# Cross-attention with residual normalisation, then a routed mixture of experts

A Trainium2 kernel in raw Bass, and a series of changes to it. Each change is traced through the code, then its result is given.

The kernel runs in passes over DRAM scratch tensors: projections, attention with clipped exponentials, an output pass with normalisation and top-8 routing, and an experts pass. Each pass opens one block in which each engine that it uses has its own instruction stream, and semaphore counts order the streams. Float32 operands are split into a high float32r part by the scalar engine and a low remainder by the vector engine, and, except for the attention scores, each product of two split operands is three accumulated matmuls. In `output_pass` the sync engine loads context and residual tiles into two slots each, and the scalar and vector engines exchange `mv_ready` and `std_ready` for each normalisation. In `experts_pass` the sync engine loads weights and routing records, the pool queue gathers token rows and adds the results to `acc`, and weight pieces for the next expert are split during the current expert's first tile.

## The inputs

The reference program's inputs, by name, type and shape:

~~~text
x: float32 [4, 1024, 1024]
ctx_2048: float32 [4, 1024, 1024]
mask_BxS2_ik0: int32 [4, 1024]
L0_xattn_Wq: float32 [1024, 1024]
L0_xattn_bq: float32 [1024]
L0_xattn_Wk: float32 [1024, 1024]
L0_xattn_bk: float32 [1024]
L0_xattn_Wv: float32 [1024, 1024]
L0_xattn_bv: float32 [1024]
L0_xattn_Wo: float32 [1024, 1024]
L0_xattn_bo: float32 [1024]
L0_xattn_ln_gamma: float32 [1024]
L0_xattn_ln_beta: float32 [1024]
L0_xattn_residual_scale: float32 []
L0_ffn_gate_weight: float32 [64, 1024]
L0_ffn_w_gate: float32 [64, 1024, 384]
L0_ffn_w_up: float32 [64, 1024, 384]
L0_ffn_w_down: float32 [64, 384, 1024]
~~~

## The kernel

This version passes the check below. Parts that the changes do not touch are left out, as marked.

~~~python
from contextlib import ExitStack
import math
import numpy as np
import concourse.bass as bass
from concourse import mybir
F32, F32R = mybir.dt.float32, mybir.dt.float32r
I32, U32 = mybir.dt.int32, mybir.dt.uint32
ALU, ACT, AX = mybir.AluOpType, mybir.ActivationFunctionType, mybir.AxisListType
P = 128
HD = 64
HALF = 512
TOPK = 8
REGION = 4096
EPS = 1e-5
CLIP = 50.0
RES_SCALE_MAX = 0.3
BIG = 3.0e38
class Scope:
    def __init__(self, nc, stack, name):
        self.nc, self.stack, self.name, self.sems = nc, stack, name, []
        stack.callback(self.clear)
    def sb(self, name, shape, dt=F32):
        return self.stack.enter_context(self.nc.sbuf_tensor(f"{self.name}_{name}", shape, dt))
    def ps(self, name, shape, dt=F32):
        return self.stack.enter_context(self.nc.psum_tensor(f"{self.name}_ps_{name}", shape, dt))
    def sem(self, name):
        self.sems.append(self.nc.alloc_semaphore(f"{self.name}_{name}"))
        return self.sems[-1]
    def clear(self):
        self.nc.clear_and_free_semaphores(self.sems)
        self.nc.all_engine_barrier()
def f32(ap):
    return ap.bitcast(F32)
def row_broadcast(dram_row, n):
    return dram_row.broadcast_to([P, n])
def projection_pass(nc, kind, actT, wT, bias, out, x=None, xnT=None):
    H, T = actT.shape
    C = H // P
    NB = T // HALF
    G = C if kind != "v" else (HALF // P) * (H // HALF)
    BANKS = 4
    S = out.shape[-1] if kind != "v" else None
    NH = H // HD
    RAW = 3
    LN = HALF // P if x is not None else 0
    HV = H // HALF
    with ExitStack() as st:
# ... lines 48 to 79 left out
        STORES = 1 if kind == "v" else 4
        act_v = actT.rearrange("(c p) t -> p c t", p=P)
        def ln_before(t, j):
            return LN * t + max(j - 1, 0)
        with nc.Block() as block:
            @block.gpsimd
            def _(pool):
# ... lines 87 to 91 left out
                if kind == "v":
                    pool.dma_start(bias_sb[:], row_broadcast(bias, H)).then_inc(bias_in, 16)
                else:
                    pool.dma_start(bias_sb[:], bias).then_inc(bias_in, 16)
                def load(t, b):
                    pool.dma_start(a_raw[:, b], act_v[:, :, bass.ds(t * HALF, HALF)]).then_inc(a_in[b], 16)
# ... lines 98 to 104 left out
            def _(sp):
                for c in range(C):
                    if c >= RAW:
                        sp.wait_ge(w_lo_done, c - RAW + 1)
                    sp.dma_start(w_raw[:, c % RAW], wT[c * P:(c + 1) * P, :]).then_inc(w_in[c % RAW], 16)
                def load_x(t, j):
                    sp.dma_start(xin[:, j % 2], x[bass.ds((LN * t + j) * P, P), :]).then_inc(x_in[j % 2], 16)
                def layernorm(t, g, last):
                    j = g // 2
                    if g % 2:
                        sp.wait_ge(xT_done, LN * t + j + 1)
                        sp.sem_inc(sp_passed, 1)
                        sp.dma_start(xnT_v[:, :, bass.ds((LN * t + j) * P, P)], xT[:, j % 2]).then_inc(xT_stored[j % 2], 16)
                    elif not last or j + 2 < LN:
                        sp.wait_ge(xn_done, LN * t + j + 1)
                        load_x(t, j + 2)
# ... lines 121 to 123 left out
                def store(i, last):
                    for b in range(2):
                        for g in range(G):
# ... lines 127 to 140 left out
                            for hh in range(2):
                                for k, tile in enumerate((o_hi, o_lo)):
# ... lines 143 to 145 left out
                                    else:
                                        dst = out[bass.ds(bh + hh, 1), k, :, t0:t0 + HALF].rearrange("o d t -> (o d) t")
                                    sp.dma_start(dst, f32(tile[hh * HD:(hh + 1) * HD, q])).then_inc(stored[q], 16)
                        if LN:
                            layernorm(2 * i + b, G - 1, last and b == 1)
# ... lines 151 to 158 left out
            def _(act):
                def split(t, b, n):
                    act.wait_ge(a_in[b], 16 * (n + 1))
                    if not (isinstance(t, int) and t < 2):
                        act.wait_ge(product_done, (t - 1) * G)
                    nc.scalar.copy(a_hi[:, b], a_raw[:, b]).then_inc(a_hi_done, 1)
                def evacuate(t, b):
                    for g in range(G):
# ... lines 167 to 171 left out
                        else:
                            act.wait_ge(product_done, n + 1)
                            nc.scalar.activation(o_hi[:, q], acc[:, g % BANKS], ACT.Identity,
                                                 bias=bias_sb[:, g:g + 1]).then_inc(o_hi_done, 1)
                        if LN and g % 2 == 0:
                            act.wait_ge(mv_done, LN * t + g // 2 + 1)
                            b_x = g // 2 % 2
                            nc.scalar.activation(std[:, b_x], mv[:, b_x, 1:2], ACT.Sqrt, bias=eps[:]).then_inc(std_done, 1)
                        if LN and g % 2:
                            j = g // 2
# ... lines 182 to 201 left out
            def _(dve):
                def split(t, b):
                    dve.wait_ge(a_hi_done, t + 1)
                    nc.vector.tensor_tensor(a_lo[:, b], a_raw[:, b], f32(a_hi[:, b]), ALU.subtract).then_inc(a_lo_done, 1)
# ... lines 206 to 223 left out
                def layernorm(t, j):
# ... lines 225 to 229 left out
                    dve.sem_inc(stats_passed, 1)
                    nc.vector.bn_aggr(mv[:, b], stats[:, b]).then_inc(mv_done, 1)
                    dve.wait_ge(std_done, n + 1)
                    nc.vector.reciprocal(rstd[:, b], std[:, b]).then_inc(rstd_done, 1)
                    dve.wait_ge(rstd_done, n + 1)
                    dve.wait_ge(t_done, ln_before(t, j))
                    nc.vector.tensor_scalar(xn[:, b], xin[:, b], mv[:, b, 0:1], rstd[:, b],
                                            ALU.subtract, ALU.mult).then_inc(xn_done, 1)
                for c in range(C):
                    dve.wait_ge(w_hi_done, c + 1)
                    nc.vector.tensor_tensor(w_lo[:, c], w_raw[:, c % RAW], f32(w_hi[:, c]), ALU.subtract).then_inc(w_lo_done, 1)
                    if c == 1:
                        split(0, 0)
                if LN:
                    nc.vector.memset(eps[:], EPS).then_inc(eps_ready, 1)
                dve.wait_ge(bias_in, 16)
                with dve.Fori(0, NB // 2 - 1) as i:
# ... lines 247 to 254 left out
            def _(pe):
                def tiles(t, b, first):
                    pe.wait_ge(a_lo_done, t + 1)
                    for g in range(G):
                        if not first or g >= BANKS:
                            pe.wait_ge(o_lo_done, t * G + g - BANKS + 1)
                        for c in range(C):
                            if first and g == 0:
                                pe.wait_ge(w_lo_done, c + 1)
                            if kind == "v":
                                r, half = g // (H // HALF), g % (H // HALF)
# ... lines 266 to 289 left out
def attention_pass(nc, kst, qst, vst, mask, ctxst, sums, B, S):
    NHB = kst.shape[0]
    NH, C, HV = NHB // B, S // P, S // HALF
    NPAIR = NHB // 2
    with ExitStack() as st:
# ... lines 295 to 310 left out
        U = 2 * C
        AHEAD = 3
        vst_v = vst.rearrange("(b c p) h d -> b p c h d", b=B, p=P)
        def stationary(b, c, k):
            return v[:, b, c, 2 * k * HD:2 * (k + 1) * HD]
        with nc.Block() as block:
# ... lines 317 to 353 left out
            def pairs(eng, body):
                n = NH // 2
                body(0, 0, 0, True)
                for bt in range(B):
                    first = 0 if bt else 1
                    if n - 1 > first:
                        with eng.Fori(first, n - 1) as i:
                            body(bt * n + i, bt, bt, False)
                    body(bt * n + n - 1, bt, bt + 1 if bt < B - 1 else None, False)
# ... lines 363 to 392 left out
                def body(pair, bt, next_bt, first):
                    for u in range(U):
                        if u + AHEAD < U:
                            scores(pair, u + AHEAD)
                        elif next_bt is not None:
                            scores(pair + 1, u + AHEAD - U)
                        values(pair, u, first)
# ... lines 400 to 402 left out
                def exponential(n, u):
                    act.wait_ge(scores_done, n + 1)
                    if not (isinstance(n, int) and n < 2):
                        act.wait_ge(clip_done, n - 1)
                    nc.scalar.activation(e32[:, u % 2], sc[:, u % 2], ACT.Exp, scale=1.0 / math.sqrt(HD)).then_inc(exp_done, 1)
                def high(n, u):
                    act.wait_ge(clip_done, n + 1)
                    if not (isinstance(n, int) and n < 2):
                        act.wait_ge(values_done, n - 1)
                    nc.scalar.copy(p_hi[:, u % 2], p32[:, u % 2]).then_inc(hi_done, 1)
                exponential(0, 0)
                def body(pair, bt, next_bt, first):
                    for u in range(U):
                        n = pair * U + u
                        if u < U - 1 or next_bt is not None:
                            exponential(n + 1, u + 1)
                        high(n, u)
                pairs(act, body)
            @block.vector
            def _(dve):
                def clip(n, u, bt):
                    dve.wait_ge(exp_done, n + 1)
                    if not (isinstance(n, int) and n < 2):
                        dve.wait_ge(lo_done, n - 1)
                    nc.vector.tensor_scalar(p32[:, u % 2], e32[:, u % 2], math.exp(-CLIP), upper[:, bt, u % C:u % C + 1],
                                            ALU.max, ALU.min).then_inc(clip_done, 1)
                def low(n, u):
                    dve.wait_ge(hi_done, n + 1)
                    nc.vector.tensor_tensor(p_lo[:, u % 2], p32[:, u % 2], f32(p_hi[:, u % 2]), ALU.subtract).then_inc(lo_done, 1)
                def context(pair, b):
                    dve.wait_ge(values_done, (2 * pair + b + 1) * C)
                    dve.wait_ge(stored[b], 32 * pair)
                    nc.vector.tensor_copy(c32[:, b], o[:, b]).then_inc(c_done, 1)
# ... lines 436 to 444 left out
                dve.wait_ge(m_done, 2)
                nc.vector.tensor_scalar(upper[:], m32[:], math.exp(-CLIP), None, ALU.max).then_inc(upper_ready, 1)
                dve.wait_ge(upper_ready, 1)
                clip(0, 0, 0)
                def body(pair, bt, next_bt, first):
                    for u in range(U):
                        n = pair * U + u
                        if u + 1 < U:
                            clip(n + 1, u + 1, bt)
                        elif next_bt is not None:
                            clip(n + 1, 0, next_bt)
                        low(n, u)
                        if u == 2 and not first:
                            context(pair - 1, 1)
                        if u == C + 2:
                            context(pair, 0)
# ... lines 461 to 472 left out
            def _(sp):
                sp.dma_start(t[:], src).then_inc(loaded, 16)
                sp.wait_ge(inverted, 1)
                sp.dma_start(dst, r[:]).then_inc(stored, 16)
                sp.wait_ge(stored, 16)
            @block.vector
            def _(dve):
                dve.wait_ge(loaded, 16)
                nc.vector.reciprocal(r[:], t[:]).then_inc(inverted, 1)
def directory(E):
    n_at, base_at, last_at, row_at = 0, E, 2 * E, 2 * E + 1
    return n_at, base_at, last_at, row_at
def table_regions(E):
    return E + 4
def output_pass(nc, ctxst, rsums, woT, bo, gamma, beta, rscale, x, gateT, acc, h2st, table, dirst):
    H, T = ctxst.shape
    C, NT, E, HV = H // P, T // P, gateT.shape[1], H // HALF
    NCOL = 3
    n_at, base_at, last_at, row_at = directory(E)
    with ExitStack() as st:
# ... lines 493 to 501 left out
        bo_hi, bo_lo = s.sb("bo_hi", [1, H], F32R), s.sb("bo_lo", [1, H], F32R)
        rs_raw, rs_sb, eps = s.sb("rs_raw", [P, 1]), s.sb("rs", [P, 1]), s.sb("eps", [P, 1])
        ident, ones, before = s.sb("ident", [P, P]), s.sb("ones", [P, P]), s.sb("before", [P, P])
        ones_row = s.sb("ones_row", [1, P], F32R)
        stats, mv, std, rstd = s.sb("stats", [P, 2, HV, 6]), s.sb("mv", [P, 2, 2]), s.sb("std", [P, 2, 1]), s.sb("rstd", [P, 2, 1])
        logits, top, top_i, top_f, diff = s.sb("logits", [P, E]), s.sb("top", [P, TOPK]), s.sb("top_i", [P, TOPK], U32), s.sb("top_f", [P, TOPK]), s.sb("diff", [P, TOPK])
        e8, esum, rsum, iota_e, rowbase = s.sb("e8", [P, TOPK]), s.sb("esum", [P, 1]), s.sb("rsum", [P, 1]), s.sb("iota_e", [P, E]), s.sb("rowbase", [P, E])
# ... lines 509 to 511 left out
        row_e, record = s.sb("row_e", [P, E]), s.sb("record", [P, 2, TOPK, 2])
        fill, zeros = s.sb("fill", [P, P, 2]), s.sb("zeros", [P, H])
        tile_id, cmp, started = s.sb("tile_id", [P, NCOL]), s.sb("cmp", [P, NCOL, E]), s.sb("started", [P, NCOL])
        first_of, row_f, row_i = s.sb("first_of", [P, NCOL]), s.sb("row_f", [P, NCOL]), s.sb("row_i", [P, NCOL], I32)
        cnt, tiles_i, tiles_f, upto, base = s.sb("cnt", [P, E]), s.sb("tiles_i", [P, E], I32), s.sb("tiles_f", [P, E]), s.sb("upto", [P, E]), s.sb("base", [P, E])
        dir_sb = s.sb("dir", [1, row_at + 1], I32)
        o = s.ps("o", [P, 2, H])
        tps, lps, pps = s.ps("tps", [P, C, P]), s.ps("lps", [P, HALF]), s.ps("pps", [P, HALF])
        w_in = [s.sem(f"w_in{i}") for i in range(4)]
        c_in, x_in = [s.sem(f"c_in{i}") for i in range(2)], [s.sem(f"x_in{i}") for i in range(2)]
        consts_in, small_in, set_up, filled = s.sem("consts_in"), s.sem("small_in"), s.sem("set_up"), s.sem("filled")
        masks_ready, rs_ready, bo_ready, fill_ready = s.sem("masks_ready"), s.sem("rs_ready"), s.sem("bo_ready"), s.sem("fill_ready")
        w_hi_done, w_lo_done = s.sem("w_hi_done"), s.sem("w_lo_done")
        cn_done, c_hi_done, c_lo_done, gemm_done, d_done = s.sem("cn_done"), s.sem("c_hi_done"), s.sem("c_lo_done"), s.sem("gemm_done"), s.sem("d_done")
        norm_step, mv_ready, std_ready, x1_done, h2_done = s.sem("norm_step"), s.sem("mv_ready"), s.sem("std_ready"), s.sem("x1_done"), s.sem("h2_done")
        t_done, h2T_done, logits_done, diff_done, e8_done = s.sem("t_done"), s.sem("h2T_done"), s.sem("logits_done"), s.sem("diff_done"), s.sem("e8_done")
        route_step, mask_done, record_done, pos_done, slot_step, slot_done = s.sem("route_step"), s.sem("mask_done"), s.sem("record_done"), s.sem("pos_done"), s.sem("slot_step"), s.sem("slot_done")
        stored, scattered = [s.sem(f"stored{i}") for i in range(2)], [s.sem(f"scattered{i}") for i in range(2)]
        pool_passed, dve_passed = s.sem("pool_passed"), s.sem("dve_passed")
        seen_ready, seen_done = s.sem("seen_ready"), s.sem("seen_done")
        count_done, dir_step, dir_done, dir_stored = s.sem("count_done"), s.sem("dir_step"), s.sem("dir_done"), s.sem("dir_stored")
        ctx_v = ctxst.rearrange("(c p) t -> p c t", p=P)
        r_v = rsums.rearrange("(c k) t -> k c t", k=2)
        REGIONS = table_regions(E)
        FILLS = REGIONS * REGION // (P * P)
        CONSTS = 3
        def known(v):
            return isinstance(v, int)
        def tiles(eng, body):
            body(0, 0, 0, True, True, False, False, False)
            body(1, 1, 0, True, True, True, False, False)
# ... lines 543 to 548 left out
            body(NT - 2, 0, n - 1, True, True, True, True, True)
            body(NT - 1, 1, n - 1, True, False, True, True, True)
            body(NT, 0, n, False, False, True, True, True)
            body(NT + 1, 1, n, False, False, False, True, True)
            body(NT + 2, 0, n + 1, False, False, False, False, True)
        with nc.Block() as block:
            @block.sync
            def _(sp):
                def load_context(i, b):
                    sp.dma_start(c_raw[:, b], ctx_v[:, :, bass.ds(i * P, P)]).then_inc(c_in[b], 16)
                    for k in range(2):
                        src = r_v[k, :, bass.ds(i * P, P)].partition_broadcast(HD)
                        sp.dma_start(r_t[k * HD:(k + 1) * HD, b], src).then_inc(c_in[b], 16)
                def load_x(i, b):
                    sp.dma_start(x_t[:, b], x[bass.ds(i * P, P), :]).then_inc(x_in[b], 16)
                for b in range(2):
                    load_context(b, b)
                    load_x(b, b)
                for c in range(C):
                    if c >= 4:
                        sp.wait_ge(w_lo_done, c - 3)
                    sp.dma_start(w_raw[:, c % 4], woT[c * P:(c + 1) * P, :]).then_inc(w_in[c % 4], 16)
                sp.wait_ge(cn_done, 1)
                load_context(2, 0)
                def body(i, b, more_context, more):
                    if more_context:
                        sp.wait_ge(cn_done, i + 2)
                        load_context(i + 3, 1 - b)
                    sp.wait_ge(x1_done, i + 1)
                    if more:
                        load_x(i + 2, b)
                    sp.dma_start(acc[bass.ds(i * P, P), :], x1[:, b]).then_inc(stored[b], 16)
                    sp.wait_ge(h2_done, i + 1)
                    sp.dma_start(h2st[bass.ds(i * P, P), :], h2[:, b]).then_inc(stored[b], 16)
                with sp.Fori(0, NT // 2 - 2) as h:
                    body(2 * h, 0, True, True)
                    body(2 * h + 1, 1, True, True)
                body(NT - 4, 0, True, True)
# ... lines 587 to 598 left out
            def _(pool):
# ... lines 600 to 627 left out
                def scatter(j, b):
                    pool.wait_ge(slot_done, j + 1)
                    pool.sem_inc(pool_passed, 1)
                    for k in range(TOPK):
                        nc.gpsimd.indirect_dma_start(
                            out=table[:, :], out_offset=bass.IndirectOffsetOnAxis(ap=slot[:, b, k:k + 1], axis=0),
                            in_=record[:, b, k, :], in_offset=None).then_inc(scattered[b], 16)
                with pool.Fori(0, NT // 2) as h:
                    scatter(2 * h, 0)
# ... lines 637 to 640 left out
            def _(pe):
                def product(i, b, h):
# ... lines 643 to 648 left out
                    for c in range(C):
                        if first:
                            pe.wait_ge(w_lo_done, c + 1)
                        nc.tensor.matmul(o[:, b, cols], c_hi[:, b, c], w_hi[:, c, cols], start=(c == 0), stop=False)
                        nc.tensor.matmul(o[:, b, cols], c_hi[:, b, c], w_lo[:, c, cols], start=False, stop=False)
# ... lines 654 to 659 left out
                def transpose(j, b):
                    pe.wait_ge(h2_done, j + 1)
                    for c in range(C):
                        last = nc.tensor.transpose(tps[:, c], h2[:, b, c * P:(c + 1) * P], ident[:])
                    last.then_inc(t_done, 1)
# ... lines 665 to 673 left out
                def positions(j, b):
                    pe.wait_ge(mask_done, j + 1)
                    nc.tensor.matmul(pps[:, 0:E], before[:], mask[:, b], start=True, stop=False)
                    nc.tensor.matmul(pps[:, 0:E], ones[:], seen[:, b], start=False, stop=True).then_inc(pos_done, 1)
                def body(i, b, n, gemm, more, norm, router, slots):
                    if router:
                        transpose(i - 2, b)
                    if gemm:
                        product(i, b, 0)
                    if slots:
                        positions(i - 3, 1 - b)
                    if router:
                        logits_of(i - 2)
                    if gemm:
                        for h in range(1, HV):
                            product(i, b, h)
                tiles(pe, body)
                pe.wait_ge(slot_done, NT)
                nc.tensor.matmul(pps[:, 0:E], ones[:], seen[:, NT % 2], start=True, stop=True).then_inc(count_done, 1)
            @block.scalar
            def _(act):
                act.dma_start(bo_row[:], bo).then_inc(small_in, 16)
                act.dma_start(rs_raw[:], rscale.broadcast_to([P, 1])).then_inc(small_in, 16)
                for c in range(C):
                    act.wait_ge(w_in[c % 4], 16 * (c // 4 + 1))
                    nc.scalar.copy(w_hi[:, c], w_raw[:, c % 4]).then_inc(w_hi_done, 1)
                    if c == 1:
                        act.wait_ge(cn_done, 1)
                        nc.scalar.copy(c_hi[:, 0], cn[:, 0]).then_inc(c_hi_done, 1)
                act.wait_ge(small_in, 32)
                nc.scalar.copy(bo_hi[:], bo_row[:]).then_inc(bo_ready, 1)
                act.wait_ge(rs_ready, 2)
                def body(i, b, n, gemm, more, norm, router, slots):
                    if router:
                        act.wait_ge(t_done, i - 1)
                        nc.scalar.copy(h2T[:], tps[:]).then_inc(h2T_done, 1)
                    if more:
                        act.wait_ge(cn_done, i + 2)
                        if not (known(i) and i < 1):
                            act.wait_ge(gemm_done, HV * i)
                        nc.scalar.copy(c_hi[:, 1 - b], cn[:, 1 - b]).then_inc(c_hi_done, 1)
                    if norm:
                        for k in range(2):
                            act.wait_ge(mv_ready, 2 * i + k - 1)
                            nc.scalar.activation(std[:, k], mv[:, k, 1:2], ACT.Sqrt, bias=eps[:]).then_inc(std_ready, 1)
                    if router:
                        act.wait_ge(diff_done, i - 1)
                        nc.scalar.activation(e8[:], diff[:], ACT.Exp, accum_out=esum[:]).then_inc(e8_done, 1)
                    if gemm:
                        act.wait_ge(gemm_done, HV * i + HV)
                        if not (known(i) and i < 2):
                            act.wait_ge(x1_done, i - 1)
                        nc.scalar.activation(d[:, b], o[:, b], ACT.Copy, scale=rs_sb[:]).then_inc(d_done, 1)
                tiles(act, body)
            @block.vector
            def _(dve):
                def divide(b, n):
                    dve.wait_ge(c_in[b], 48 * (n + 1))
                    nc.vector.tensor_tensor(cn[:, b], c_raw[:, b], r_t[:, b], ALU.mult).then_inc(cn_done, 1)
                def context_low(i, b):
                    dve.wait_ge(c_hi_done, i + 1)
                    nc.vector.tensor_tensor(c_lo[:, b], cn[:, b], f32(c_hi[:, b]), ALU.subtract).then_inc(c_lo_done, 1)
                def carry_wait():
                    dve.sem_inc(dve_passed, 1)
                NORM_STEPS = 2 * (HV + 1) + 2
                def moments(i, k, src, at):
                    for h in range(HV):
                        nc.vector.bn_stats(stats[:, k, h], src[:, h * HALF:(h + 1) * HALF]).then_inc(norm_step, 1)
                    dve.wait_ge(norm_step, NORM_STEPS * i + at + HV)
                    carry_wait()
                    nc.vector.bn_aggr(mv[:, k], stats[:, k]).then_inc(mv_ready, 1)
                    dve.wait_ge(std_ready, 2 * i + k + 1)
                    nc.vector.reciprocal(rstd[:, k], std[:, k]).then_inc(norm_step, 1)
                    dve.wait_ge(norm_step, NORM_STEPS * i + at + HV + 1)
                def normalize(i, b, x_count):
                    dve.wait_ge(d_done, i + 1)
                    moments(i, 0, d[:, b], 0)
                    nc.vector.scalar_tensor_tensor(out=scaled[:], in0=d[:, b], scalar=mv[:, 0, 0:1], in1=gamma_sb[:],
                                                   op0=ALU.subtract, op1=ALU.mult).then_inc(norm_step, 1)
                    dve.wait_ge(norm_step, NORM_STEPS * i + HV + 2)
# ... lines 754 to 766 left out
                ROUTE_STEPS = 6
                def route(j, b, done_before):
                    def step(k):
                        dve.wait_ge(route_step, ROUTE_STEPS * j + k)
# ... lines 771 to 777 left out
                    nc.vector.max_index(top_i[:], top[:], logits[:]).then_inc(route_step, 1)
                    nc.vector.tensor_scalar(diff[:], top[:], top[:, 0:1], None, ALU.subtract).then_inc(diff_done, 1)
                    step(3)
                    nc.vector.tensor_copy(top_f[:], top_i[:]).then_inc(route_step, 1)
# ... lines 782 to 794 left out
                    dve.wait_ge(scattered[b], 16 * TOPK * done_before)
                    nc.vector.tensor_scalar(record[:, b, :, 1], e8[:], rsum[:], None, ALU.mult).then_inc(record_done, 1)
                    nc.vector.tensor_copy(record[:].bitcast(I32)[:, b, :, 0], token[:].broadcast_to([P, TOPK])).then_inc(record_done, 1)
                    dve.wait_ge(record_done, 3 * j + 2)
                    nc.vector.tensor_scalar(token[:], token[:], float(P), None, ALU.add).then_inc(record_done, 1)
                def slots(j, b):
                    dve.wait_ge(pos_done, j + 1)
# ... lines 802 to 807 left out
                    nc.vector.tensor_copy(slot[:, b], slot_f[:]).then_inc(slot_done, 1)
                nc.vector.memset(eps[:], EPS).then_inc(rs_ready, 1)
                nc.vector.memset(seen[:, 0], 0.0).then_inc(seen_ready, 1)
                dve.wait_ge(c_in[0], 48)
                for c in range(C):
# ... lines 813 to 815 left out
                    dve.wait_ge(w_hi_done, c + 1)
                    nc.vector.tensor_tensor(w_lo[:, c], w_raw[:, c % 4], f32(w_hi[:, c]), ALU.subtract).then_inc(w_lo_done, 1)
                dve.wait_ge(small_in, 32)
                nc.vector.tensor_scalar(rs_sb[:], rs_raw[:], 0.0, RES_SCALE_MAX, ALU.max, ALU.min).then_inc(rs_ready, 1)
# ... lines 820 to 824 left out
                dve.wait_ge(consts_in, 16 * CONSTS)
                def body(i, b, n, gemm, more, norm, router, slot):
                    if more:
                        divide(1 - b, n + b)
                    if norm:
                        normalize(i - 1, 1 - b, 16 * (n + b))
                    if more:
                        context_low(i + 1, 1 - b)
                    if slot:
                        slots(i - 3, 1 - b)
                    if router:
                        route(i - 2, b, n - 1)
                tiles(dve, body)
                steps = [0]
                def step(instruction):
                    instruction.then_inc(dir_step, 1)
                    steps[0] += 1
                    dve.wait_ge(dir_step, steps[0])
# ... lines 843 to 864 left out
def experts_pass(nc, h2st, table, dirst, w_gate, w_up, w_down, acc):
    E, H, I = w_gate.shape
    C, CI, HV = H // P, I // P, H // HALF
    n_at, base_at, last_at, row_at = directory(E)
    NDIR = dirst.shape[1]
    MAX_TILES = NDIR - row_at - 1
    with ExitStack() as st:
# ... lines 872 to 891 left out
        def pieces(b):
            for k, raw in enumerate((raw_g, raw_u)):
                for c in range(0, C, 2):
                    yield raw[:, c:c + 2], raw_in[k], gu_hi[:, b, k, c:c + 2], gu_lo[:, b, k, c:c + 2]
            for c in range(CI):
                yield raw_d[:, c], raw_in[2], d_hi[:, b, c], d_lo[:, b, c]
        PIECES = C + CI
        EARLY = 3
        def experts(eng, body):
            with eng.Fori(0, E // 2 - 1) as h:
                body(2 * h, 0, True, True)
                body(2 * h + 1, 1, True, True)
            body(E - 2, 0, True, False)
            body(E - 1, 1, False, False)
        def expert_tiles(eng, e, first_tile, tile):
            n = eng.value_load(dir_sb[0:1, bass.ds(n_at + e, 1)], min_val=1, max_val=REGION // P)
            base = eng.value_load(dir_sb[0:1, bass.ds(base_at + e, 1)], min_val=0, max_val=MAX_TILES - 64)
            first_tile(base)
            with eng.If(n > 1):
                with eng.Fori(1, n) as j:
                    tile(base + j)
        with nc.Block() as block:
            @block.sync
            def _(sp):
                sp.dma_start(dir_sb[:], dirst).then_inc(dir_in, 16)
                for k, (raw, src) in enumerate(((raw_g, w_gate), (raw_u, w_up), (raw_d, w_down))):
                    sp.dma_start(raw[:], src[0].rearrange("(c p) i -> p c i", p=P)).then_inc(raw_in[k], 16)
                sp.wait_ge(dir_in, 16)
                last_tile = sp.value_load(dir_sb[0:1, last_at:last_at + 1], min_val=E - 1, max_val=MAX_TILES - 2)
                def load_weights(e):
                    split_then = (C // 2, C, PIECES)
                    for k, (raw, src) in enumerate(((raw_g, w_gate), (raw_u, w_up), (raw_d, w_down))):
                        sp.wait_ge(w_lo_done, PIECES * (e - 1) + split_then[k])
                        sp.sem_inc(sp_passed, 1)
                        sp.dma_start(raw[:], src[bass.ds(e, 1)].rearrange("o (c p) i -> p (o c) i", p=P)).then_inc(raw_in[k], 16)
                def record(dst, t, sem):
                    row = sp.value_load(dir_sb[0:1, bass.ds(row_at + 1 + t, 1)], min_val=0, max_val=table.shape[0] - P)
                    sp.dma_start(dst[:], table[bass.ds(row, P), :]).then_inc(sem, 16)
                record(rec_g, 0, rec_g_in)
                for t in range(2):
                    sp.wait_ge(gathered, 16 * (t + 1))
                    record(rec_g, t + 1, rec_g_in)
                load_weights(1)
                def tile(t):
                    sp.wait_ge(added, 16 * t)
                    sp.sem_inc(sp_passed, 1)
                    record(rec_s, t - 1, rec_s_in)
                    sp.wait_ge(gathered, 16 * (t + 3))
                    sp.sem_inc(sp_passed, 1)
                    record(rec_g, t + 3, rec_g_in)
                def expert(e, b, has_next, has_second):
                    def first(t):
                        tile(t)
                        if has_second:
                            load_weights(e + 2)
                    expert_tiles(sp, e, first, tile)
                experts(sp, expert)
                sp.wait_ge(added, 16 * last_tile + 16)
                record(rec_s, last_tile, rec_s_in)
                sp.wait_ge(rec_g_in, 16 * last_tile + 64)
                sp.sem_inc(sp_passed, 1)
                sp.wait_ge(added, 16 * last_tile + 32)
                sp.sem_inc(sp_passed, 1)
            @block.gpsimd
            def _(pool):
                nc.gpsimd.memset(ident[:], 0.0).then_inc(set_up, 1)
                pool.wait_ge(set_up, 1)
                nc.gpsimd.affine_select(out=ident[:], in_=ident[:], compare_op=ALU.not_equal, fill=1.0, base=0,
                                        pattern=[[-1, P]], channel_multiplier=1).then_inc(ready, 1)
                pool.wait_ge(dir_in, 16)
                last_tile = pool.value_load(dir_sb[0:1, last_at:last_at + 1], min_val=E - 1, max_val=MAX_TILES - 2)
                def gather(t):
                    pool.wait_ge(rec_g_in, 16 * (t + 1))
                    pool.wait_ge(xT_done, t)
                    pool.sem_inc(pool_passed, 1)
                    nc.gpsimd.indirect_dma_start(
                        out=tokens[:], out_offset=None, in_=h2st[:, :],
                        in_offset=bass.IndirectOffsetOnAxis(ap=rec_g[:].bitcast(I32)[:, 0:1], axis=0)).then_inc(gathered, 16)
                def add(t):
                    pool.wait_ge(y_done, t + 2)
                    pool.sem_inc(pool_passed, 1)
                    nc.gpsimd.indirect_dma_start(
                        out=acc[:, :], out_offset=bass.IndirectOffsetOnAxis(ap=rec_s[:].bitcast(I32)[:, 0:1], axis=0),
                        in_=y[:], in_offset=None, compute_op=ALU.add).then_inc(added, 16)
                gather(0)
                gather(1)
# ... lines 978 to 982 left out
            def _(pe):
                pe.wait_ge(ready, 4)
                pe.wait_ge(dir_in, 16)
                def transpose_tokens(t):
                    pe.wait_ge(gathered, 16 * (t + 1))
                    for c in range(C):
                        last = nc.tensor.transpose(xT_ps[:, c], tokens[:, c * P:(c + 1) * P], ident[:])
                    last.then_inc(xT_done, 1)
                def down(t, b):
                    pe.wait_ge(hT_lo_done, t + 1)
                    pe.wait_ge(y_done, t + 1)
                    for h in range(HV):
                        cols = slice(h * HALF, (h + 1) * HALF)
                        for c in range(CI):
                            nc.tensor.matmul(y_ps[:, cols], hT_hi[:, c], d_hi[:, b, c, cols], start=(c == 0), stop=False)
                            nc.tensor.matmul(y_ps[:, cols], hT_hi[:, c], d_lo[:, b, c, cols], start=False, stop=False)
                            last = nc.tensor.matmul(y_ps[:, cols], hT_lo[:, c], d_hi[:, b, c, cols], start=False, stop=(c == CI - 1))
                    last.then_inc(down_done, 1)
                def tile(t, b, b_before):
                    pe.wait_ge(xT_lo_done, t + 1)
                    pe.wait_ge(hidden_done, t)
                    for k, o in enumerate((gate_ps, up_ps)):
                        for c in range(C):
                            nc.tensor.matmul(o[:, 0:I], xT_hi[:, c], gu_hi[:, b, k, c], start=(c == 0), stop=False)
                            nc.tensor.matmul(o[:, 0:I], xT_hi[:, c], gu_lo[:, b, k, c], start=False, stop=False)
                            last = nc.tensor.matmul(o[:, 0:I], xT_lo[:, c], gu_hi[:, b, k, c], start=False, stop=(c == C - 1))
                        last.then_inc(gu_done, 1)
                    transpose_tokens(t + 1)
                    down(t - 1, b_before)
                    pe.wait_ge(hidden_done, t + 1)
                    for c in range(CI):
                        last = nc.tensor.transpose(hT_ps[:, c], hidden[:, c * P:(c + 1) * P], ident[:])
                    last.then_inc(hT_done, 1)
                transpose_tokens(0)
                def expert(e, b, has_next, has_second):
                    pe.wait_ge(w_lo_done, PIECES * (e + 1))
                    expert_tiles(pe, e, lambda t: tile(t, b, 1 - b), lambda t: tile(t, b, b))
                experts(pe, expert)
                last_tile = pe.value_load(dir_sb[0:1, last_at:last_at + 1], min_val=E - 1, max_val=MAX_TILES - 2)
                down(last_tile, (E - 1) % 2)
            @block.scalar
            def _(act):
                def split(e, b, lo, hi):
                    for n, (raw, loaded, high, low) in enumerate(pieces(b)):
                        if lo <= n < hi:
                            act.wait_ge(loaded, 16 * (e + 1))
                            nc.scalar.copy(high, raw).then_inc(w_hi_done, 1)
                def tokens_high(t):
                    act.wait_ge(xT_done, t + 1)
                    nc.scalar.copy(xT_hi[:], xT_ps[:]).then_inc(xT_hi_done, 1)
                def output(t):
                    act.wait_ge(down_done, t + 2)
                    act.wait_ge(rec_s_in, 16 * (t + 2))
                    nc.scalar.activation(y[:], y_ps[:], ACT.Copy, scale=rec_s[:, 1:2]).then_inc(y_done, 1)
                def tile(t, e=None, b=None):
                    act.wait_ge(gu_done, 2 * t + 1)
                    act.wait_ge(hidden_done, t)
                    nc.scalar.activation(silu[:], gate_ps[:, 0:I], ACT.Silu).then_inc(silu_done, 1)
                    tokens_high(t + 1)
                    if e is not None:
                        split(e, b, 0, EARLY)
                    output(t - 1)
                    act.wait_ge(hT_done, t + 1)
                    nc.scalar.copy(hT_hi[:], hT_ps).then_inc(hT_hi_done, 1)
                    if e is not None:
                        split(e, b, EARLY, PIECES)
                act.wait_ge(dir_in, 16)
                split(0, 0, 0, PIECES)
                tokens_high(0)
                def expert(e, b, has_next, has_second):
                    if has_next:
                        expert_tiles(act, e, lambda t: tile(t, e + 1, 1 - b), tile)
                    else:
                        expert_tiles(act, e, tile, tile)
                experts(act, expert)
                last_tile = act.value_load(dir_sb[0:1, last_at:last_at + 1], min_val=E - 1, max_val=MAX_TILES - 2)
                output(last_tile)
            @block.vector
            def _(dve):
                def split(e, b, lo, hi):
                    for n, (raw, loaded, high, low) in enumerate(pieces(b)):
                        if lo <= n < hi:
                            dve.wait_ge(w_hi_done, PIECES * e + n + 1)
                            nc.vector.tensor_tensor(low, raw, f32(high), ALU.subtract).then_inc(w_lo_done, 1)
                def tokens_low(t):
                    dve.wait_ge(xT_hi_done, t + 1)
                    nc.vector.tensor_tensor(xT_lo[:], xT_ps[:], f32(xT_hi[:]), ALU.subtract).then_inc(xT_lo_done, 1)
                def tile(t, e=None, b=None):
                    dve.wait_ge(silu_done, t + 1)
                    dve.wait_ge(gu_done, 2 * t + 2)
                    dve.wait_ge(hT_done, t)
                    nc.vector.tensor_tensor(hidden[:], silu[:], up_ps[:, 0:I], ALU.mult).then_inc(hidden_done, 1)
                    tokens_low(t + 1)
                    if e is not None:
                        split(e, b, 0, EARLY)
                    dve.wait_ge(hT_hi_done, t + 1)
                    nc.vector.tensor_tensor(hT_lo[:], hT_ps, f32(hT_hi[:]), ALU.subtract).then_inc(hT_lo_done, 1)
                    if e is not None:
                        split(e, b, EARLY, PIECES)
# ... lines 1082 to 1088 left out
                def expert(e, b, has_next, has_second):
                    if has_next:
                        expert_tiles(dve, e, lambda t: tile(t, e + 1, 1 - b), tile)
                    else:
                        expert_tiles(dve, e, tile, tile)
                experts(dve, expert)
def cross_attention_and_experts(nc, x, ctxT, mask, wqT, bq, wkT, bk, wvT, bv, woT, bo, gamma, beta, rscale,
                                gateT, w_gate, w_up, w_down, out):
    H, T = ctxT.shape
    B, E = mask.shape[1], w_gate.shape[0]
    S, NH = T // B, H // HD
    def scratch(name, shape, dt=F32):
        return nc.dram_tensor(name, shape, dt, kind="Internal").ap()
# ... lines 1102 to 1113 left out
def kernel(**inputs):
# ... lines 1115 to 1118 left out
    B, S, H = x.shape
    T = B * S
    def transposed(name):
        return given[name].reshape(-1, H).T
    def by_feature(name):
        return given[name].reshape(H // P, P).T
    def row(name):
        return given[name].reshape(1, -1)
# ... lines 1127 to 1140 left out
    for name, a in laid.items():
        a = np.ascontiguousarray(a)
        arrays[f"in_{name}"] = a
        args[name] = nc.dram_tensor(f"in_{name}", a.shape, mybir.dt.from_np(a.dtype), kind="ExternalInput").ap()
    out = nc.dram_tensor("out", (T + P, H), F32, kind="ExternalOutput").ap()
# ... lines 1146 to 1149 left out
~~~

## The check

Each version is built for the chip and then run in the instruction-level simulator with its race detector on. The run must end, and the outputs must be finite and agree with the reference within bounds. A version can fail by a data race (a PSUM bank conflict among them), a semaphore race, a deadlock, NaN or inf, wrong values, a read of memory that it has not written, or a refusal by the build. The simulator fills memory that was never written with NaN and refuses most reads of bytes that still belong to an earlier tile.

## Change 1, to the kernel above

This one passes the check and is taken as given; a later change starts from it.

~~~diff
--- before.py
+++ after.py
@@ -930,6 +930,7 @@
                 record(rec_g, 0, rec_g_in)
                 for t in range(2):
                     sp.wait_ge(gathered, 16 * (t + 1))
+                    sp.sem_inc(sp_passed, 1)
                     record(rec_g, t + 1, rec_g_in)
                 load_weights(1)
                 def tile(t):
@@ -949,7 +950,6 @@
                 sp.wait_ge(added, 16 * last_tile + 16)
                 record(rec_s, last_tile, rec_s_in)
                 sp.wait_ge(rec_g_in, 16 * last_tile + 64)
-                sp.sem_inc(sp_passed, 1)
                 sp.wait_ge(added, 16 * last_tile + 32)
                 sp.sem_inc(sp_passed, 1)
             @block.gpsimd
~~~

## Change 2, to the kernel above

~~~diff
--- before.py
+++ after.py
@@ -998,10 +998,12 @@
                             nc.tensor.matmul(y_ps[:, cols], hT_hi[:, c], d_lo[:, b, c, cols], start=False, stop=False)
                             last = nc.tensor.matmul(y_ps[:, cols], hT_lo[:, c], d_hi[:, b, c, cols], start=False, stop=(c == CI - 1))
                     last.then_inc(down_done, 1)
-                def tile(t, b, b_before):
+                def tile(t, b, b_before, e=None):
                     pe.wait_ge(xT_lo_done, t + 1)
                     pe.wait_ge(hidden_done, t)
                     for k, o in enumerate((gate_ps, up_ps)):
+                        if e is not None:
+                            pe.wait_ge(w_lo_done, PIECES * e + (k + 1) * (C // 2))
                         for c in range(C):
                             nc.tensor.matmul(o[:, 0:I], xT_hi[:, c], gu_hi[:, b, k, c], start=(c == 0), stop=False)
                             nc.tensor.matmul(o[:, 0:I], xT_hi[:, c], gu_lo[:, b, k, c], start=False, stop=False)
@@ -1013,10 +1015,11 @@
                     for c in range(CI):
                         last = nc.tensor.transpose(hT_ps[:, c], hidden[:, c * P:(c + 1) * P], ident[:])
                     last.then_inc(hT_done, 1)
+                    if e is not None:
+                        pe.wait_ge(w_lo_done, PIECES * e + PIECES)
                 transpose_tokens(0)
                 def expert(e, b, has_next, has_second):
-                    pe.wait_ge(w_lo_done, PIECES * (e + 1))
-                    expert_tiles(pe, e, lambda t: tile(t, b, 1 - b), lambda t: tile(t, b, b))
+                    expert_tiles(pe, e, lambda t: tile(t, b, 1 - b, e), lambda t: tile(t, b, b))
                 experts(pe, expert)
                 last_tile = pe.value_load(dir_sb[0:1, last_at:last_at + 1], min_val=E - 1, max_val=MAX_TILES - 2)
                 down(last_tile, (E - 1) % 2)
~~~

The tensor engine's single `w_lo_done` wait per expert is split into one before the gate products, one before the up products and one ending the expert's first tile. Two things are to be checked: whether each count covers every `gu_hi` and `gu_lo` piece the following matmuls read, and whether the last wait holds before any `down` reads that expert's `d_hi` and `d_lo`.

`pieces(b)` yields C // 2 gate pieces, C // 2 up pieces and CI down pieces, together `PIECES = C + CI`. The vector engine subtracts them in that order, each behind `w_hi_done` for its own piece and each adding 1 to `w_lo_done`. The Trainium skill's page "TensorE: Matmul & The Clock Gate" calls that engine's queue strict FIFO, so `PIECES * e + m` means that m pieces of expert e have both halves. At k = 0 the wait is for C // 2, all gate pieces; at k = 1 for C, all up pieces. Of the weights, the matmuls at k read only `gu_hi[:, b, k, c]` and `gu_lo[:, b, k, c]`.

An expert's first tile runs `down(t - 1, 1 - b)` on the other slot; for e = 0 the removed wait said nothing of that slot either. Expert e's `d_hi` and `d_lo` in slot b are first read by its second tile, the next expert's first tile or the closing `down`, all behind `PIECES * e + PIECES` in program order. `split(e + 1, ...)` runs during the preceding expert's first tile, so that total needs no work of expert e's own tiles and the later wait closes no circle.

Verdict: it passes the check.

Result: the version passed the check.

## Change 3, on top of change 1

~~~diff
--- before.py
+++ after.py
@@ -524,6 +524,7 @@
         w_hi_done, w_lo_done = s.sem("w_hi_done"), s.sem("w_lo_done")
         cn_done, c_hi_done, c_lo_done, gemm_done, d_done = s.sem("cn_done"), s.sem("c_hi_done"), s.sem("c_lo_done"), s.sem("gemm_done"), s.sem("d_done")
         norm_step, mv_ready, std_ready, x1_done, h2_done = s.sem("norm_step"), s.sem("mv_ready"), s.sem("std_ready"), s.sem("x1_done"), s.sem("h2_done")
+        shift_done = s.sem("shift_done")
         t_done, h2T_done, logits_done, diff_done, e8_done = s.sem("t_done"), s.sem("h2T_done"), s.sem("logits_done"), s.sem("diff_done"), s.sem("e8_done")
         route_step, mask_done, record_done, pos_done, slot_step, slot_done = s.sem("route_step"), s.sem("mask_done"), s.sem("record_done"), s.sem("pos_done"), s.sem("slot_step"), s.sem("slot_done")
         stored, scattered = [s.sem(f"stored{i}") for i in range(2)], [s.sem(f"scattered{i}") for i in range(2)]
@@ -561,13 +562,14 @@
                         sp.dma_start(r_t[k * HD:(k + 1) * HD, b], src).then_inc(c_in[b], 16)
                 def load_x(i, b):
                     sp.dma_start(x_t[:, b], x[bass.ds(i * P, P), :]).then_inc(x_in[b], 16)
-                for b in range(2):
-                    load_context(b, b)
-                    load_x(b, b)
+                load_context(0, 0)
                 for c in range(C):
                     if c >= 4:
                         sp.wait_ge(w_lo_done, c - 3)
                     sp.dma_start(w_raw[:, c % 4], woT[c * P:(c + 1) * P, :]).then_inc(w_in[c % 4], 16)
+                load_context(1, 1)
+                load_x(0, 0)
+                load_x(1, 1)
                 sp.wait_ge(cn_done, 1)
                 load_context(2, 0)
                 def body(i, b, more_context, more):
~~~

In `output_pass`, a semaphore `shift_done` is allocated, and the sync engine now issues `load_context(1, 1)` and both first `load_x` calls after the `woT` loads. Two things are to be checked: whether the `w_lo_done` counts awaited between `woT` loads can be reached without the loads now behind them, and whether every wait on `c_in` and `x_in` still matches the load whose data it guards.

From c = 4 the sync engine awaits `w_lo_done` at `c - 3`, 1 to C - 4. The vector engine enters its weight loop behind `dve.wait_ge(c_in[0], 48)`, met by the three DMAs of `load_context(0, 0)`, still issued first. Each step needs `w_hi_done`, which needs `w_in`; at c = 1 the scalar engine also needs `cn_done` 1, for `cn[:, 0]`. Slot 1 comes later: `body(0, 0, 0, ...)` runs `divide(1, 0)`, and the scalar engine awaits its `cn_done` 2 only in that body. The weight counts therefore rise without the moved loads.

`divide(1, 0)` awaits `c_in[1]` at 48, exactly the three DMAs of `load_context(1, 1)`. The next load of slot 1, `load_context(3, 1)`, stands behind `cn_done` 2, so no other load contributes to that 48; `load_context(2, 0)` likewise stays behind `cn_done` 1. Each `load_x` adds 16 to its own `x_in[b]` once, and body 1 passes `16 * (n + b)` = 16 for tile 0. Reloads wait for `x1_done`. `shift_done` only joins the list that `clear` frees.

Verdict: it passes the check.

Result: the version passed the check.

## Change 4, to the kernel above

~~~diff
--- before.py
+++ after.py
@@ -568,6 +568,9 @@
                     if c >= 4:
                         sp.wait_ge(w_lo_done, c - 3)
                     sp.dma_start(w_raw[:, c % 4], woT[c * P:(c + 1) * P, :]).then_inc(w_in[c % 4], 16)
+                load_context(1, 1)
+                load_x(0, 0)
+                load_x(1, 1)
                 sp.wait_ge(cn_done, 1)
                 load_context(2, 0)
                 def body(i, b, more_context, more):
@@ -703,10 +706,15 @@
                 act.wait_ge(small_in, 32)
                 nc.scalar.copy(bo_hi[:], bo_row[:]).then_inc(bo_ready, 1)
                 act.wait_ge(rs_ready, 2)
+                def root(j, k):
+                    act.wait_ge(mv_ready, 2 * j + k + 1)
+                    nc.scalar.activation(std[:, k], mv[:, k, 1:2], ACT.Sqrt, bias=eps[:]).then_inc(std_ready, 1)
                 def body(i, b, n, gemm, more, norm, router, slots):
                     if router:
                         act.wait_ge(t_done, i - 1)
                         nc.scalar.copy(h2T[:], tps[:]).then_inc(h2T_done, 1)
+                    if norm:
+                        root(i - 1, 0)
                     if more:
                         act.wait_ge(cn_done, i + 2)
                         if not (known(i) and i < 1):
~~~

In `output_pass`, the sync engine also issues `load_context(1, 1)`, `load_x(0, 0)` and `load_x(1, 1)` after the `woT` loads, and the scalar engine's `body` also calls a new `root(i - 1, 0)`. Two things are to be checked: whether each awaited `c_in` or `x_in` count means its buffer is loaded and no longer being written, and whether each awaited `std_ready` count means the matching `std[:, k]` is written.

`load_context` issues three DMAs of 16 each, so the first `load_context(1, 1)` takes `c_in[1]` from 0 to 48. The opening loop stays, so the copy after the `woT` loads writes `c_raw[:, 1]` and `r_t[:, 1]` again and takes the count to 64, 80 and 96. The vector engine's first body runs `divide(1, 0)`, which awaits `48 * (n + 1)` = 48. The first load alone meets that. The repeat does not wait for `cn_done` 2, so nothing orders its write of `c_raw[:, 1]`, the one reaching 64, against the divide's read: a data race. Its bytes equal the first load's, so tile 1 would survive on a chip. But tile 3's divide awaits 96, which the two loads of tile 1 already supply, leaving `load_context(3, 1)` unguarded.

The repeated `load_x` calls likewise add a second 16 to each `x_in[b]`. `root(i - 1, 0)` makes three `std_ready` increments per tile where `moments` counts two. Both matter only from body 1, the first with `norm` true; `divide(1, 0)` runs in body 0, so its read of `c_raw` is met first.

Verdict: it fails with a data race.

Result: the version failed with a data race.

~~~text
RaceCondition: Single-core race (core 0)
READ(out_c_raw) without proper synchronization with prior op WRITE(out_c_raw) that updates out_c_in1 to 64, but this READ only waited on out_c_in1 >= 48 since its last clear or decrement (35 increments before that are not counted). The prior op is SDMA packets on HWDGE queue of SP (qSPDynamicHW) engines 0,1,2,3,4,5,6,7,8,9,10,11,12,13,14,15 (#1131 on engine 0).
Prior Instruction I-10560 :  SP DMACopy out=[dt.float32@out_c_raw_set+1024:[[2048, 128], [128, 8], [1, 128]]] in=[dt.float32@ctxst_set+128:[[4096, 128], [524288, 8], [1, 128]]] queue=qSPDynamicHW mode=Copy oob_is_err=True cce_op=AluOpType.bypass single_packet=False ant_dge_precooked=True  update:S[out_c_in1]+=16
[cut]
~~~
